# A change to a kernel

A Trainium2 kernel in Tile for eight cores. Each change is traced through the code before it is run; then its result is given, and at the end why.

## The inputs

From the reference program:

~~~python
kernel_name = 'mk_flamingo_gated_d1_seqx_r4_d8b72b'
~~~

The reference program's inputs, by name, type and shape, before any split over the cores:

~~~text
x: bfloat16 [8, 512, 256]
ctx_1024: bfloat16 [8, 1024, 256]
g_xattn: bfloat16 [1]
g_ffn: bfloat16 [1]
L0_xattn_cos: bfloat16 [1024, 32]
L0_xattn_sin: bfloat16 [1024, 32]
L0_xattn_ln_lat_g: bfloat16 [256]
L0_xattn_ln_lat_b: bfloat16 [256]
L0_xattn_ln_ctx_g: bfloat16 [256]
L0_xattn_ln_ctx_b: bfloat16 [256]
L0_xattn_Wq: bfloat16 [256, 1024]
L0_xattn_Wkv: bfloat16 [256, 2048]
L0_xattn_Wo: bfloat16 [1024, 256]
L0_xattn_bo: bfloat16 [256]
L0_ffn_router_w: bfloat16 [64, 256]
L0_ffn_correction_bias: bfloat16 [64]
L0_ffn_up_w: bfloat16 [64, 256, 128]
L0_ffn_down_w: bfloat16 [64, 128, 256]
L0_ffn_shared_up_w: bfloat16 [256, 512]
L0_ffn_shared_down_w: bfloat16 [512, 256]
~~~

## The kernel

This version passes the check below.

~~~python
from contextlib import ExitStack
import concourse.bass as bass
import concourse.tile as tile
from concourse import mybir
from concourse.masks import make_identity
F32 = mybir.dt.float32
BF = mybir.dt.bfloat16
ACT = mybir.ActivationFunctionType
ALU = mybir.AluOpType
AX = mybir.AxisListType
PSUM = bass.MemoryType.PSUM
DRAM = bass.MemoryType.DRAM
CLIP = 11.0
E_LO = 2.789468092868925e-10
EPS = 1e-5
def input_shard_spec():
    b = ("core_a", "core_b", "hbm")
    return {"x": (b, None, None), "ctx_1024": (b, None, None)}
def kernel(tc, ins, outs):
    nc = tc.nc
    V, S, G, T, SY = nc.vector, nc.scalar, nc.gpsimd, nc.tensor, nc.sync
    out = outs[0]
    def after(ins_, dep):
        tc.add_manual_dep(ins_.ins, dep.ins.name,
                          mybir.DependencyInfo(mybir.DependencyClass.Sync, mybir.DependencyReason.DATA),
                          reason="pace the load")
    es = ExitStack()
    con = es.enter_context(tc.tile_pool(name="con", bufs=1))
    pp = es.enter_context(tc.tile_pool(name="pp", bufs=2, space=PSUM))
    dr = es.enter_context(tc.tile_pool(name="dr", bufs=1, space=DRAM))
    eb = ExitStack()
    pb = eb.enter_context(tc.tile_pool(name="pb", bufs=1, side="right"))
    wb = eb.enter_context(tc.tile_pool(name="wb", bufs=2, side="right"))
    ea = ExitStack()
    pa = ea.enter_context(tc.tile_pool(name="pa", bufs=1))
    wa = ea.enter_context(tc.tile_pool(name="wa", bufs=2))
    idf = con.tile([128, 128], F32, name="idf")
    idb = con.tile([128, 128], BF, name="idb")
    make_identity(nc, idf[:])
    G.tensor_copy(idb[:], idf[:])
    mhalf = con.tile([128, 4], F32, name="mhalf")
    V.memset(mhalf[:], -0.5)
    warm = con.tile([128, 2], F32, name="warm")
    S.activation(warm[:], mhalf[:, 0:2], ACT.Exp)
    kT = pb.tile([128, 8, 1024], BF, name="kT")
    zw = kT[:, 0, 0:512]
    V.memset(zw, 0.0)
    sgn = con.tile([128, 1], F32, name="sgn")
    for r in range(4):
        V.memset(sgn[r * 32:(r + 1) * 32, :], -1.0 if r % 2 == 0 else 1.0)
    ctx = pa.tile([128, 8, 256], BF, name="ctx")
    x = pa.tile([128, 4, 256], BF, name="x")
    wkv = pa.tile([128, 2, 2048], BF, name="wkv")
    wq = pa.tile([128, 2, 1024], BF, name="wq")
    wo = con.tile([128, 8, 256], BF, name="wo")
    cs = pa.tile([128, 2, 8, 32], BF, name="cs")
    lnp = pa.tile([128, 4, 2], BF, name="lnp")
    gts = con.tile([128, 2], BF, name="gts")
    bo = pa.tile([128, 256], BF, name="bo")
    rw = con.tile([64, 256], BF, name="rw")
    cbias = con.tile([128, 64], BF, name="cbias")
    upw = con.tile([128, 64, 2, 128], BF, name="upw")
    dnw = con.tile([128, 64, 256], BF, name="dnw")
    suw = con.tile([128, 2, 512], BF, name="suw")
    sdw = con.tile([128, 4, 256], BF, name="sdw")
    cin = ins["ctx_1024"][0, :, :].rearrange("(p i) d -> p i d", i=8)
    for c in range(4):
        SY.dma_start(out=ctx[:, 2 * c:2 * c + 2, :], in_=cin[:, 2 * c:2 * c + 2, :])
    S.dma_start(out=cs[:, 0], in_=ins["L0_xattn_cos"][:, :].rearrange("(p i) d -> p i d", i=8))
    S.dma_start(out=cs[:, 1], in_=ins["L0_xattn_sin"][:, :].rearrange("(p i) d -> p i d", i=8))
    S.dma_start(out=x[:], in_=ins["x"][0, :, :].rearrange("(p i) d -> p i d", i=4))
    for j, nm in enumerate(("ln_ctx_g", "ln_ctx_b", "ln_lat_g", "ln_lat_b")):
        G.dma_start(out=lnp[:, j, :], in_=ins["L0_xattn_" + nm][:].rearrange("(p h) -> p h", h=2))
    wkvv = ins["L0_xattn_Wkv"][:, :].rearrange("(p h) c -> p h c", h=2)
    wqv = ins["L0_xattn_Wq"][:, :].rearrange("(p h) c -> p h c", h=2)
    SY.dma_start(out=wkv[:, :, 0:512], in_=wkvv[:, :, 0:512])
    SY.dma_start(out=wq[:, :, 0:512], in_=wqv[:, :, 0:512])
    SY.dma_start(out=wkv[:, :, 1024:1536], in_=wkvv[:, :, 1024:1536])
    SY.dma_start(out=wkv[:, :, 512:1024], in_=wkvv[:, :, 512:1024])
    SY.dma_start(out=wkv[:, :, 1536:2048], in_=wkvv[:, :, 1536:2048])
    SY.dma_start(out=wq[:, :, 512:1024], in_=wqv[:, :, 512:1024])
    SY.dma_start(out=gts[:, 0:1], in_=ins["g_xattn"][None, :].to_broadcast([128, 1]))
    SY.dma_start(out=gts[:, 1:2], in_=ins["g_ffn"][None, :].to_broadcast([128, 1]))
    SY.dma_start(out=bo[:], in_=ins["L0_xattn_bo"][None, :].to_broadcast([128, 256]))
    def late_loads():
        SY.dma_start(out=cbias[:], in_=ins["L0_ffn_correction_bias"][None, :].to_broadcast([128, 64]))
        SY.dma_start(out=rw[:], in_=ins["L0_ffn_router_w"][:, :])
        SY.dma_start(out=wo[:], in_=ins["L0_xattn_Wo"][:, :].rearrange("(k p) c -> p k c", p=128))
        SY.dma_start(out=suw[:], in_=ins["L0_ffn_shared_up_w"][:, :].rearrange("(p h) c -> p h c", h=2))
        SY.dma_start(out=sdw[:], in_=ins["L0_ffn_shared_down_w"][:, :].rearrange("(k p) c -> p k c", p=128))
    def load_experts(c, dep):
        e0 = c * 8
        a = G.dma_start(out=upw[:, e0:e0 + 8],
                        in_=ins["L0_ffn_up_w"][e0:e0 + 8].rearrange("e (p h) c -> p e h c", h=2))
        b = G.dma_start(out=dnw[:, e0:e0 + 8], in_=ins["L0_ffn_down_w"][e0:e0 + 8].rearrange("e p c -> p e c"))
        after(a, dep)
        after(b, dep)
    from concourse.mybir import EngineType as ET
    es.enter_context(tc.manual_schedule(engines={ET.PE, ET.Activation, ET.DVE}))
    def ln_stats(pool, src, tiles, nm):
        n = len(tiles)
        st = pool.tile([128, n, 6], F32, name=nm + "st")
        mv = pool.tile([128, n, 2], F32, name=nm + "mv")
        for k, i in enumerate(tiles):
            V.bn_stats(st[:, k, :], src[:, i, :])
        for k in range(n):
            V.bn_aggr(mv[:, k, :], st[:, k, :])
        return mv
    ln32 = pa.tile([128, 4, 2], F32, name="ln32")
    chat = pa.tile([128, 8, 256], BF, name="chat")
    ctxT = pa.tile([128, 2, 1024], BF, name="ctxT")
    latT = pa.tile([128, 2, 512], BF, name="latT")
    cs4 = pa.tile([128, 2, 8, 4, 32], BF, name="cs4")
    for c in range(2):
        for r in range(4):
            S.copy(cs4[:, c, :, r, :], cs[:, c])
    csT = pa.tile([128, 2, 1024], BF, name="csT")
    def cs_half(c, half):
        pt = pp.tile([128, 512], BF, name="pt", tag="gen")
        for i in range(4):
            T.transpose(pt[:, i * 128:(i + 1) * 128], cs4[:, c, half * 4 + i].rearrange("p r d -> p (r d)"), idb[:])
        dst = csT[:, c, half * 512:(half + 1) * 512]
        if c == 0:
            S.copy(dst, pt[:])
        else:
            V.tensor_scalar(dst, pt[:], sgn[:, 0:1], None, ALU.mult)
    lst = {}
    def stats(q):
        mv = ln_stats(pa, ctx, (2 * q, 2 * q + 1), f"c{q}")
        ve = pa.tile([128, 2], F32, name=f"cve{q}")
        V.tensor_scalar(ve[:], mv[:, :, 1], EPS, None, ALU.add)
        rs = pa.tile([128, 2], F32, name=f"crs{q}")
        G.tensor_tensor(rs[:], ve[:], mhalf[:, 0:2], ALU.pow)
        lst[q] = (mv, rs)
    def hat(q):
        mv, rs = lst[q]
        for k in range(2):
            i = 2 * q + k
            V.tensor_scalar(chat[:, i, :], ctx[:, i, :], mv[:, k, 0:1], rs[:, k:k + 1], ALU.subtract, ALU.mult)
    def ctx_tr(q):
        pt = pp.tile([128, 2, 256], BF, name="pt", tag="gen")
        for h in range(2):
            for k in range(2):
                T.transpose(pt[:, h, k * 128:(k + 1) * 128], chat[:, 2 * q + k, h::2], idb[:])
        for h in range(2):
            S.activation(ctxT[:, h, q * 256:(q + 1) * 256], pt[:, h, :], ACT.Identity,
                         bias=ln32[:, 1, h:h + 1], scale=ln32[:, 0, h:h + 1])
    xst = {}
    def x_stats():
        mv = ln_stats(pa, x, range(4), "x")
        ve = pa.tile([128, 4], F32, name="xve")
        V.tensor_scalar(ve[:], mv[:, :, 1], 1.0 + EPS, EPS * EPS, ALU.mult, ALU.add)
        rs = pa.tile([128, 4], F32, name="xrs")
        G.tensor_tensor(rs[:], ve[:], mhalf[:], ALU.pow)
        xst[0] = (mv, rs)
    xhat = pa.tile([128, 4, 256], BF, name="xhat")
    def x_hat():
        mv, rs = xst[0]
        for i in range(4):
            V.tensor_scalar(xhat[:, i, :], x[:, i, :], mv[:, i, 0:1], rs[:, i:i + 1], ALU.subtract, ALU.mult)
    def lat_half(h):
        pt = pp.tile([128, 512], BF, name="pt", tag="gen")
        for i in range(4):
            T.transpose(pt[:, i * 128:(i + 1) * 128], xhat[:, i, h::2], idb[:])
        if h == 0:
            S.activation(latT[:, h, :], pt[:], ACT.Identity, bias=ln32[:, 3, h:h + 1], scale=ln32[:, 2, h:h + 1])
        else:
            V.tensor_scalar(latT[:, h, :], pt[:], ln32[:, 2, h:h + 1], ln32[:, 3, h:h + 1], ALU.mult, ALU.add)
    th = con.tile([128, 2], F32, name="th")
    vv = pb.tile([128, 8, 16, 65], BF, name="vv")
    G.memset(vv[:, :, :, 64:65], 1.0)
    qT = pb.tile([128, 8, 512], BF, name="qT")
    attnT = [con.tile([128, 8, 256], BF, name=f"attnT{i}") for i in range(2)]
    rot = [0]
    def ptile(nm):
        rot[0] += 1
        if rot[0] % 3 == 0:
            return pp.tile([128, 512], F32, name=nm, tag="y", bufs=1)
        return pp.tile([128, 512], F32, name=nm, tag="gen")
    def vpiece(c, st):
        pv = ptile("pv")
        for h in range(2):
            T.matmul(pv[:], ctxT[:, h, st * 128:(st + 1) * 128], wkv[:, h, 1024 + c * 512:1024 + (c + 1) * 512],
                     start=(h == 0), stop=(h == 1))
        dst = vv[:, st, c * 8:(c + 1) * 8, 0:64]
        s_ = pv[:].rearrange("p (a b) -> p a b", b=64)
        if st % 2 == 0:
            S.copy(dst, s_)
        else:
            V.tensor_copy(dst, s_)
    krs = {}
    def kpiece(p, c):
        if c == 0:
            krs[p] = wa.tile([128, 1024], BF, name="kr")
        kr = krs[p]
        pk = ptile("pk")
        for h in range(2):
            T.matmul(pk[:], wkv[:, h, p * 128:(p + 1) * 128], ctxT[:, h, c * 512:(c + 1) * 512],
                     start=(h == 0), stop=(h == 1))
        S.copy(kr[:, c * 512:(c + 1) * 512], pk[:])
        if c == 1:
            ks = wa.tile([128, 1024], BF, name="ks")
            krs[p] = (kr, ks)
            for b in range(4):
                o = b ^ 1
                (SY if b % 2 == 0 else G).dma_start(out=ks[b * 32:(b + 1) * 32, :], in_=kr[o * 32:(o + 1) * 32, :])
    def qpiece(p, hf):
        pq = ptile("pq") if hf == 0 else pp.tile([128, 512], F32, name="pq", tag="gen")
        n0 = hf * 256
        for h in range(2):
            T.matmul(pq[:, 0:256], wq[:, h, p * 128:(p + 1) * 128], latT[:, h, n0:n0 + 256], start=(h == 0), stop=(h == 1))
        V.tensor_copy(qT[:, p, n0:n0 + 256], pq[:, 0:256])
    def rope1(p):
        t1 = wa.tile([128, 1024], BF, name="t1")
        dep = V.tensor_tensor(t1[:], krs[p][0][:], csT[:, 0, :], ALU.mult)
        if p >= 2:
            load_experts(p - 2, dep)
        krs[p] = (t1, krs[p][1])
    def rope2(p):
        t1, ks = krs[p]
        t2 = wa.tile([128, 1024], BF, name="t2")
        V.tensor_tensor(t2[:], ks[:], csT[:, 1, :], ALU.mult)
        krs[p] = (t1, t2)
    def rope3(p):
        t1, t2 = krs.pop(p)
        V.tensor_tensor(kT[:, p, :], t1[:], t2[:], ALU.add)
    sc_, pe_, pc_, av_, at_ = {}, {}, {}, {}, {}
    def dec(g):
        return g // 32, (g // 4) % 8, g % 4
    def qk(g):
        hf, p, u = dec(g)
        sc = pp.tile([128, 2, 2, 256], F32, name="sc", tag="sc")
        for s2 in range(2):
            st = 2 * u + s2
            for hh in range(2):
                a = hh * 64
                T.matmul(sc[:, hh, s2, :], kT[a:a + 64, p, st * 128:(st + 1) * 128],
                         qT[a:a + 64, p, hf * 256:hf * 256 + 256], start=True, stop=True)
        pe = wb.tile([128, 2, 2, 256], BF, name="pe", bufs=3)
        S.activation(pe[:], sc[:], ACT.Exp, bias=-CLIP, scale=0.125)
        pe_[g] = pe
    def clip(g):
        pc = wb.tile([128, 2, 2, 256], BF, name="pc", bufs=4)
        V.tensor_scalar(pc[:], pe_.pop(g)[:], 1.0, E_LO, ALU.min, ALU.max)
        pc_[g] = pc
    def avm(g):
        hf, p, u = dec(g)
        if u == 0:
            av_[0] = pp.tile([128, 2, 2, 65], F32, name="av", tag="av", bufs=1)
        av, pc = av_[0], pc_.pop(g)
        for s2 in range(2):
            for hh in range(2):
                for nt in range(2):
                    T.matmul(av[:, hh, nt, :], pc[:, hh, s2, nt * 128:(nt + 1) * 128],
                             vv[:, 2 * u + s2, 2 * p + hh, :], start=(u + s2 + hh + nt == 0),
                             stop=(u == 3 and s2 == 1), skip_group_check=True)
        if u == 3:
            rc = wb.tile([128, 2, 2, 1], F32, name="rc")
            V.reciprocal(rc[:], av[:, :, :, 64:65])
            attn = wb.tile([128, 2, 2, 64], BF, name="attn")
            V.tensor_tensor(attn[:].rearrange("p n h d -> p h n d"), av[:, :, :, 0:64],
                            rc[:].to_broadcast([128, 2, 2, 64]), ALU.mult)
            at_[g] = attn
    def fin(g):
        hf, p, u = dec(g)
        attn = at_.pop(g)
        pt = pp.tile([128, 256], BF, name="pta", tag="gen")
        for nt in range(2):
            T.transpose(pt[:, nt * 128:(nt + 1) * 128], attn[:, nt].rearrange("p h d -> p (h d)"), idb[:])
        V.tensor_copy(attnT[hf][:, p, :], pt[:])
    def spin(n):
        pz = pp.tile([128, 512], F32, name="pz", tag="av", bufs=1)
        for _ in range(n):
            T.matmul(pz[:], zw[:, 0:128], zw, start=True, stop=True)
    spin(9)
    S.copy(ln32[:, 0:2], lnp[:, 0:2])
    stats(0)
    stats(1)
    hat(0)
    ctx_tr(0)
    cs_half(0, 0)
    spin(1)
    stats(2)
    hat(1)
    ctx_tr(1)
    cs_half(0, 1)
    kpiece(0, 0)
    stats(3)
    hat(2)
    spin(1)
    ctx_tr(2)
    hat(3)
    ctx_tr(3)
    spin(2)
    kpiece(0, 1)
    x_stats()
    S.copy(ln32[:, 2:4], lnp[:, 2:4])
    x_hat()
    cs_half(1, 0)
    cs_half(1, 1)
    rope1(0)
    lat_half(0)
    lat_half(1)
    qpiece(0, 0)
    kpiece(1, 0)
    kpiece(1, 1)
    rope2(0)
    rope3(0)
    vpiece(0, 0)
    vpiece(0, 1)
    late_loads()
    S.activation(th[:], gts[:], ACT.Tanh)
    xb = con.tile([128, 4, 256], F32, name="xb")
    def make_xb():
        tbo = pa.tile([128, 256], F32, name="tbo")
        V.tensor_scalar(tbo[:], bo[:], th[:, 0:1], None, ALU.mult)
        dep = V.tensor_tensor(xb[:], x[:], tbo[:].unsqueeze(1).to_broadcast([128, 4, 256]), ALU.add)
        load_experts(6, dep)
        load_experts(7, dep)
    fills = {}
    def put(slot, *fs):
        fills.setdefault(slot, []).extend(fs)
    lates = {}
    def late(slot, *fs):
        lates.setdefault(slot, []).extend(fs)
    put(0, lambda: vpiece(0, 2))
    late(0, lambda: rope1(1))
    late(1, lambda: rope2(1))
    late(2, lambda: rope3(1))
    put(1, lambda: vpiece(0, 3), lambda: kpiece(2, 0))
    put(2, lambda: vpiece(0, 4), lambda: kpiece(2, 1), lambda: qpiece(1, 0))
    late(3, lambda: rope1(2))
    late(5, lambda: rope2(2))
    late(6, lambda: rope3(2))
    put(3, lambda: vpiece(0, 5))
    put(4, lambda: vpiece(0, 6))
    put(5, lambda: vpiece(0, 7), lambda: qpiece(2, 0))
    for p in range(3, 8):
        put(4 * p - 9, lambda p=p: kpiece(p, 0))
        put(4 * p - 8, lambda p=p: kpiece(p, 1))
        put(4 * p - 6, lambda p=p: qpiece(p, 0))
        late(4 * p - 7, lambda p=p: rope1(p))
        late(4 * p - 5, lambda p=p: rope2(p))
        late(4 * p - 4, lambda p=p: rope3(p))
    for i, s0 in enumerate((6, 9, 10, 13, 14, 17, 18, 18)):
        put(s0, lambda i=i: vpiece(1, i))
    for p in range(8):
        put(21 + p + p // 2, lambda p=p: qpiece(p, 1))
    late(27, make_xb)
    x1 = con.tile([128, 4, 256], F32, name="x1")
    rT = con.tile([128, 2, 64], F32, name="rT")
    xTb = [con.tile([128, 2, 256], BF, name=f"xTb{i}") for i in range(2)]
    cBs = {}
    def trans(hf, pool, pf):
        if hf == 0:
            rwf = pf.tile([64, 256], F32, name="rwf")
            V.tensor_copy(rwf[:], rw[:])
            pt = pp.tile([128, 2, 64], F32, name="ptr", tag="gen")
            for h in range(2):
                T.transpose(pt[:, h, :], rwf[:, h::2], idf[0:64, 0:64])
            V.tensor_copy(rT[:], pt[:])
        mv1 = pf.tile([128, 2, 2], F32, name=f"mv1{hf}")
        st1 = pf.tile([128, 2, 6], F32, name=f"st1{hf}")
        vt = pf.tile([128, 2], F32, name=f"vt{hf}")
        frs = pf.tile([128, 2], F32, name=f"frs{hf}")
        po = [None, None]
        def wo_(nt):
            po[nt] = pp.tile([128, 256], F32, name="po", tag="gen")
            for k in range(8):
                T.matmul(po[nt][:], attnT[hf][:, k, nt * 128:(nt + 1) * 128], wo[:, k, :], start=(k == 0), stop=(k == 7))
        def x1_(nt):
            V.scalar_tensor_tensor(x1[:, 2 * hf + nt, :], po[nt][:], th[:, 0:1], xb[:, 2 * hf + nt, :], ALU.mult, ALU.add)
        def bn_(nt):
            V.bn_stats(st1[:, nt, :], x1[:, 2 * hf + nt, :])
        wo_(0)
        yield
        x1_(0)
        wo_(1)
        yield
        bn_(0)
        x1_(1)
        yield
        V.bn_aggr(mv1[:, 0, :], st1[:, 0, :])
        bn_(1)
        V.bn_aggr(mv1[:, 1, :], st1[:, 1, :])
        V.tensor_scalar(vt[:], mv1[:, :, 1], EPS, None, ALU.add)
        G.tensor_tensor(frs[:], vt[:], mhalf[:, 0:2], ALU.pow)
        yield
        yield
        xn = pf.tile([128, 2, 256], F32, name="xn", tag="xn")
        for i in range(2):
            V.tensor_scalar(xn[:, i, :], x1[:, 2 * hf + i, :], mv1[:, i, 0:1], frs[:, i:i + 1],
                            ALU.subtract, ALU.mult)
        yield
        yield
        xTf = pf.tile([128, 2, 256], F32, name="xTf", tag="xTf")
        pt = pp.tile([128, 2, 256], F32, name="ptf", tag="gen")
        for h in range(2):
            for i in range(2):
                T.transpose(pt[:, h, i * 128:(i + 1) * 128], xn[:, i, h::2], idf[:])
        yield
        S.copy(xTf[:], pt[:])
        V.tensor_copy(xTb[hf][:], pt[:])
        yield
        yield
        plg = pp.tile([128, 2, 64], F32, name="plg", tag="gen")
        for i in range(2):
            for h in range(2):
                T.matmul(plg[:, i, :], xTf[:, h, i * 128:(i + 1) * 128], rT[:, h, :], start=(h == 0), stop=(h == 1))
        tl = lambda n, *sh, dt=F32: pf.tile([128, *sh], dt, name=n, tag="r_" + n)
        sco = tl("sco", 2, 64)
        S.activation(sco[:], plg[:], ACT.Exp, scale=-1.0)
        yield
        sfc = tl("sfc", 2, 64)
        V.tensor_scalar(sco[:], sco[:], 1.0, None, ALU.add)
        V.reciprocal(sco[:, 0, :], sco[:, 0, :])
        yield
        V.reciprocal(sco[:, 1, :], sco[:, 1, :])
        V.tensor_tensor(sfc[:], sco[:], cbias[:].unsqueeze(1).to_broadcast([128, 2, 64]), ALU.add)
        yield
        a = sfc[:].rearrange("p i (g e) -> p (i g) e", e=8)
        t8 = tl("t8", 16, 8)
        for k in range(16):
            V.max(t8[:, k, :], a[:, k, :])
            if k % 6 == 5:
                yield
        gs = tl("gs", 2, 8)
        V.tensor_tensor(gs[:].rearrange("p i g -> p (i g)"), t8[:, :, 0], t8[:, :, 1], ALU.add)
        g8 = tl("g8", 2, 8)
        yield
        for i in range(2):
            V.max(g8[:, i, :], gs[:, i, :])
        gm = tl("gm", 2, 8)
        V.tensor_tensor(gm[:], gs[:], g8[:, :, 3:4].to_broadcast([128, 2, 8]), ALU.is_ge)
        yield
        msk = tl("msk", 2, 64)
        V.tensor_tensor(msk[:].rearrange("p i (g e) -> p (i g) e", e=8), a,
                        gm[:].rearrange("p i g -> p (i g)").unsqueeze(2).to_broadcast([128, 16, 8]), ALU.mult)
        m8, rp = tl("m8", 2, 8), tl("rep", 2, 64)
        for i in range(2):
            V.max(m8[:, i, :], msk[:, i, :])
        yield
        for i in range(2):
            V.match_replace(rp[:, i, :], m8[:, i, :], msk[:, i, :], -1e30)
        w = tl("w", 2, 64)
        V.tensor_tensor(w[:], rp[:], msk[:], ALU.is_lt)
        yield
        V.tensor_tensor(w[:], w[:], sco[:], ALU.mult)
        ws = tl("ws", 2)
        V.tensor_reduce(ws[:], w[:], AX.X, ALU.add)
        yield
        V.tensor_scalar(ws[:], ws[:], 1e-20, 0.4, ALU.add, ALU.mult)
        wr = tl("wr", 2, 1)
        V.reciprocal(wr[:, :, 0], ws[:])
        cmb = tl("cmb", 2, 64, dt=BF)
        V.tensor_tensor(cmb[:], w[:], wr[:].to_broadcast([128, 2, 64]), ALU.mult)
        yield
        yield
        pc = pp.tile([64, 256], BF, name="pcT", tag="gen")
        for i in range(2):
            T.transpose(pc[:, i * 128:(i + 1) * 128], cmb[:, i, :], idb[:])
        yield
        cT = con.tile([64, 256], BF, name=f"cT{hf}")
        V.tensor_copy(cT[:], pc[:])
        cd = dr.tile([64, 256], BF, name=f"cd{hf}")
        SY.dma_start(out=cd[:], in_=cT[:])
        cB = pool.tile([128, 64, 256], BF, name=f"cB{hf}")
        cBs[hf] = cB
        for c in range(8):
            SY.dma_start(out=cB[:, c * 8:(c + 1) * 8, :],
                         in_=cd[c * 8:(c + 1) * 8, :].unsqueeze(0).to_broadcast([128, 8, 256]))
    NE = 68
    pools = {}
    class Ffn:
        def __init__(self, t0, nt, steps, ytag, lag):
            self.t0, self.nt, self.blocks, self.lag = t0, nt, steps, lag
            self.y = pp.tile([128, nt, 256], F32, name=f"y{t0}", tag=ytag, bufs=1)
            self.j = 0
            self.hs = {}
        def up(self, j):
            bl, tag, pool = self.blocks[j]
            work = pools[pool]
            n, hf, N = len(bl), self.t0 // 2, self.nt * 128
            n0 = (self.t0 % 2) * 128
            sc = pp.tile([128, n, N], F32, name="u", tag=tag)
            for k, b in enumerate(bl):
                for h in range(2):
                    wt = suw[:, h, b * 128:(b + 1) * 128] if b < 4 else upw[:, b - 4, h, :]
                    T.matmul(sc[:, k, :], wt, xTb[hf][:, h, n0:n0 + N], start=(h == 0), stop=(h == 1))
            r = work.tile([128, n, N], BF, name="r")
            S.activation(r[:], sc[:], ACT.Relu)
            hh = work.tile([128, n, N], BF, name="hh")
            if bl[-1] < 4:
                V.tensor_tensor(hh[:], r[:], r[:], ALU.mult)
            else:
                q = work.tile([128, n, N], BF, name="q")
                if hf == 0 and pool == "g" and j % 2:
                    S.activation(q[:], r[:], ACT.Square)
                else:
                    V.tensor_tensor(q[:], r[:], r[:], ALU.mult)
                V.tensor_tensor(hh[:], q[:], cBs[hf][:, bl[0] - 4:bl[0] - 4 + n, n0:n0 + N], ALU.mult)
            self.hs[j] = hh
        def down(self, j):
            hh = self.hs.pop(j)
            for k, b in enumerate(self.blocks[j][0]):
                wt = sdw[:, b, :] if b < 4 else dnw[:, b - 4, :]
                for i in range(self.nt):
                    T.matmul(self.y[:, i, :], hh[:, k, i * 128:(i + 1) * 128], wt,
                             start=(b == 0 and i == 0), stop=(b == NE - 1), skip_group_check=True)
        def step(self):
            nj = len(self.blocks)
            j = self.j
            if j >= nj + self.lag:
                return False
            if j < nj:
                self.up(j)
            if j >= self.lag:
                self.down(j - self.lag)
            self.j += 1
            return True
        def finish(self):
            while self.step():
                pass
            t0, nt = self.t0, self.nt
            yo = con.tile([128, nt * 256], BF, name=f"yo{t0}")
            V.scalar_tensor_tensor(yo[:], self.y[:].rearrange("p a b -> p (a b)"), th[:, 1:2],
                                   x1[:, t0:t0 + nt, :].rearrange("p a b -> p (a b)"), ALU.mult, ALU.add)
            return yo
    def emit(t0, nt, yo):
        ev = pg.tile([128, 8, nt * 256], BF, name=f"ev{t0}", tag=f"ev{nt}")
        with tc.collective(replica_groups=[list(range(8))], shared_outs=[ev[:]], sems=1) as cc:
            (recv,) = cc.sems
            inc = cc.remote_dma_broadcast_einops(ev[:], yo[:], remote_sem=recv, repeat="R p f -> S p R f")
            cc.wait_inc(recv, inc, acquire=[ev[:]])
        SY.dma_start(out=out[:, :, :].rearrange("r (p i) d -> p r (i d)", i=4)[:, :, t0 * 256:(t0 + nt) * 256],
                     in_=ev[:])
    LAG = 3
    st = {}
    seqA = {}
    for s in (48, 52):
        seqA[s] = 1
    for g in range(64):
        if g == 34:
            ea.close()
            ef = ExitStack()
            pf = ef.enter_context(tc.tile_pool(name="pf", bufs=1, reuse_waits="tile"))
            wf = ef.enter_context(tc.tile_pool(name="wf", bufs=3, reuse_waits="tile"))
            pools["f"] = wf
            st["t"] = trans(0, pf, pf)
        qk(g)
        for f in fills.get(g, ()):
            f()
        if g >= LAG:
            avm(g - LAG)
        if g >= 1:
            clip(g - 1)
        if g % 4 == LAG % 4 and g > 4:
            fin(g - LAG - 1)
        for f in lates.get(g, ()):
            f()
        if g >= 36 and st["t"]:
            next(st["t"], None)
        for _ in range(seqA.get(g, 0)):
            if "f" not in st:
                st["f"] = Ffn(0, 2, [([2 * j, 2 * j + 1], "gen", "f") for j in range(7)]
                              + [([2 * j, 2 * j + 1], "sc", "g") for j in range(7, 34)], "y", 2)
            st["f"].step()
    fA = st["f"]
    clip(63)
    avm(61)
    avm(62)
    avm(63)
    fA.step()
    fin(63)
    eb.close()
    eg = ExitStack()
    pg = eg.enter_context(tc.tile_pool(name="pg", bufs=1, side="right", reuse_waits="tile"))
    wg = eg.enter_context(tc.tile_pool(name="wg", bufs=3, side="right", reuse_waits="tile"))
    pools["g"] = wg
    for _ in trans(1, pg, pf):
        fA.step()
    emit(0, 2, fA.finish())
    bl = [[0, 1, 2, 3]] + [list(range(b, min(b + 8, NE))) for b in range(4, 60, 8)] + [[60, 61, 62, 63], [64, 65], [66, 67]]
    f2 = Ffn(2, 1, [(b, "sc", "g") for b in bl[:-3] + [list(range(60, 68))]], "av", 2)
    emit(2, 1, f2.finish())
    f3 = Ffn(3, 1, [(b, "sc", "g") for b in bl], "y", 2)
    emit(3, 1, f3.finish())
    eg.close()
    ef.close()
    es.close()
~~~

## The check

Each version is built for the chip and then run in the instruction-level simulator with its race detector on. The run must end, and the outputs must be finite and agree with the reference within bounds. A version can fail by a data race, a semaphore race, a deadlock, NaN or inf, wrong values, a read of memory that it has not written, or a refusal by the build. The simulator fills memory that was never written with NaN and refuses most reads of bytes that still belong to an earlier tile. Tile gives a tile its slot at its first write; tiles of one tag take their slots in the order in which the code first writes them, while other ready work may be reordered; a deadlock over slots is found when the kernel is built.

## Change 1, to the kernel above

~~~diff
--- before.py
+++ after.py
@@ -12,11 +12,12 @@
 DRAM = bass.MemoryType.DRAM
 CLIP = 11.0
 E_LO = 2.789468092868925e-10
+R_MAX_BITS = 0x49742400
 EPS = 1e-5
 def input_shard_spec():
     b = ("core_a", "core_b", "hbm")
     return {"x": (b, None, None), "ctx_1024": (b, None, None)}
-def kernel(tc, ins, outs):
+def run(tc, ins, outs, safe, fxp):
     nc = tc.nc
     V, S, G, T, SY = nc.vector, nc.scalar, nc.gpsimd, nc.tensor, nc.sync
     out = outs[0]
@@ -224,7 +225,8 @@
     def rope3(p):
         t1, t2 = krs.pop(p)
         V.tensor_tensor(kT[:, p, :], t1[:], t2[:], ALU.add)
-    sc_, pe_, pc_, av_, at_ = {}, {}, {}, {}, {}
+    rcs = con.tile([128, 2, 8, 2, 2, 1], F32, name="rcs")
+    pe_, pc_, av_, at_ = {}, {}, {}, {}
     def dec(g):
         return g // 32, (g // 4) % 8, g % 4
     def qk(g):
@@ -255,11 +257,11 @@
                              vv[:, 2 * u + s2, 2 * p + hh, :], start=(u + s2 + hh + nt == 0),
                              stop=(u == 3 and s2 == 1), skip_group_check=True)
         if u == 3:
-            rc = wb.tile([128, 2, 2, 1], F32, name="rc")
-            V.reciprocal(rc[:], av[:, :, :, 64:65])
+            rc = rcs[:, hf, p]
+            V.reciprocal(rc, av[:, :, :, 64:65])
             attn = wb.tile([128, 2, 2, 64], BF, name="attn")
             V.tensor_tensor(attn[:].rearrange("p n h d -> p h n d"), av[:, :, :, 0:64],
-                            rc[:].to_broadcast([128, 2, 2, 64]), ALU.mult)
+                            rc.to_broadcast([128, 2, 2, 64]), ALU.mult)
             at_[g] = attn
     def fin(g):
         hf, p, u = dec(g)
@@ -268,6 +270,39 @@
         for nt in range(2):
             T.transpose(pt[:, nt * 128:(nt + 1) * 128], attn[:, nt].rearrange("p h d -> p (h d)"), idb[:])
         V.tensor_copy(attnT[hf][:, p, :], pt[:])
+    def exact(hf):
+        for p in range(8):
+            attn = wb.tile([128, 2, 2, 64], BF, name="attn")
+            for hh in range(2):
+                a = hh * 64
+                for nt in range(2):
+                    n0 = hf * 256 + nt * 128
+                    sc = pp.tile([128, 2, 512], F32, name="sc", tag="sc")
+                    for c in range(2):
+                        T.matmul(sc[:, c, :], qT[a:a + 64, p, n0:n0 + 128], kT[a:a + 64, p, c * 512:(c + 1) * 512],
+                                 start=True, stop=True)
+                    sc1 = sc[:].rearrange("p a b -> p (a b)")
+                    cl = wb.tile([128, 1024], F32, name="cl", bufs=1)
+                    V.tensor_scalar(cl[:], sc1, 8.0 * CLIP, -8.0 * CLIP, ALU.min, ALU.max)
+                    nm = wb.tile([128, 1], F32, name="nm")
+                    V.tensor_reduce(nm[:], cl[:], AX.X, ALU.max)
+                    V.tensor_scalar(nm[:], nm[:], -0.125, None, ALU.mult)
+                    pe = wb.tile([128, 1024], BF, name="pe")
+                    S.activation(pe[:], cl[:], ACT.Exp, bias=nm[:, 0:1], scale=0.125)
+                    pt = pp.tile([128, 1024], BF, name="pt", tag="gen")
+                    for st in range(8):
+                        T.transpose(pt[:, st * 128:(st + 1) * 128], pe[:, st * 128:(st + 1) * 128], idb[:])
+                    pc = wb.tile([128, 1024], BF, name="pc")
+                    V.tensor_copy(pc[:], pt[:])
+                    av = pp.tile([128, 65], F32, name="av", tag="av", bufs=1)
+                    for st in range(8):
+                        T.matmul(av[:], pc[:, st * 128:(st + 1) * 128], vv[:, st, 2 * p + hh, :],
+                                 start=(st == 0), stop=(st == 7))
+                    rr = wb.tile([128, 1], F32, name="rr")
+                    V.reciprocal(rr[:], av[:, 64:65])
+                    V.tensor_scalar(attn[:, nt, hh, :], av[:, 0:64], rr[:, 0:1], None, ALU.mult)
+            at_[hf * 32 + p * 4] = attn
+            fin(hf * 32 + p * 4)
     def spin(n):
         pz = pp.tile([128, 512], F32, name="pz", tag="av", bufs=1)
         for _ in range(n):
@@ -460,7 +495,7 @@
         for i in range(2):
             T.transpose(pc[:, i * 128:(i + 1) * 128], cmb[:, i, :], idb[:])
         yield
-        cT = con.tile([64, 256], BF, name=f"cT{hf}")
+        cT = con.tile([64, 256], BF, name="cT")
         V.tensor_copy(cT[:], pc[:])
         cd = dr.tile([64, 256], BF, name=f"cd{hf}")
         SY.dma_start(out=cd[:], in_=cT[:])
@@ -518,22 +553,57 @@
                 self.down(j - self.lag)
             self.j += 1
             return True
-        def finish(self):
+        def finish(self, flag=False):
             while self.step():
                 pass
             t0, nt = self.t0, self.nt
-            yo = con.tile([128, nt * 256], BF, name=f"yo{t0}")
-            V.scalar_tensor_tensor(yo[:], self.y[:].rearrange("p a b -> p (a b)"), th[:, 1:2],
+            n = nt * 256
+            yo = con.tile([128, n + (2 if flag else 0)], BF, name=f"yo{t0}")
+            V.scalar_tensor_tensor(yo[:, 0:n], self.y[:].rearrange("p a b -> p (a b)"), th[:, 1:2],
                                    x1[:, t0:t0 + nt, :].rearrange("p a b -> p (a b)"), ALU.mult, ALU.add)
+            if flag:
+                V.tensor_reduce(yo[:, n:n + 2].bitcast(F32), rcs[:].rearrange("p a b c d o -> p (a b c d o)"), AX.X,
+                                ALU.max)
             return yo
     def emit(t0, nt, yo):
-        ev = pg.tile([128, 8, nt * 256], BF, name=f"ev{t0}", tag=f"ev{nt}")
+        n = nt * 256
+        w = yo.shape[1]
+        ev = pg.tile([128, 8, w], BF, name=f"ev{t0}", tag=f"ev{nt}")
         with tc.collective(replica_groups=[list(range(8))], shared_outs=[ev[:]], sems=1) as cc:
             (recv,) = cc.sems
             inc = cc.remote_dma_broadcast_einops(ev[:], yo[:], remote_sem=recv, repeat="R p f -> S p R f")
             cc.wait_inc(recv, inc, acquire=[ev[:]])
-        SY.dma_start(out=out[:, :, :].rearrange("r (p i) d -> p r (i d)", i=4)[:, :, t0 * 256:(t0 + nt) * 256],
-                     in_=ev[:])
+        SY.dma_start(out=out[:, :, :].rearrange("r (p i) d -> p r (i d)", i=4)[:, :, t0 * 256:t0 * 256 + n],
+                     in_=ev[:, :, 0:n])
+        return ev
+    def close():
+        eg.close()
+        ef.close()
+        es.close()
+    if safe:
+        for s in sorted(set(fills) | set(lates)):
+            for f in fills.get(s, []) + lates.get(s, []):
+                f()
+        exact(0)
+        exact(1)
+        ea.close()
+        ef = ExitStack()
+        pf = ef.enter_context(tc.tile_pool(name="pf", bufs=1, reuse_waits="tile"))
+        wf = ef.enter_context(tc.tile_pool(name="wf", bufs=3, reuse_waits="tile"))
+        for _ in trans(0, pf, pf):
+            pass
+        eb.close()
+        eg = ExitStack()
+        pg = eg.enter_context(tc.tile_pool(name="pg", bufs=1, side="right", reuse_waits="tile"))
+        wg = eg.enter_context(tc.tile_pool(name="wg", bufs=3, side="right", reuse_waits="tile"))
+        pools["g"] = wg
+        for _ in trans(1, pg, pf):
+            pass
+        for t0 in (0, 2):
+            f = Ffn(t0, 2, [(list(range(b, b + 4)), "sc", "g") for b in range(0, NE, 4)], "y", 1)
+            emit(t0, 2, f.finish())
+        close()
+        return None
     LAG = 3
     st = {}
     seqA = {}
@@ -579,12 +649,27 @@
     pools["g"] = wg
     for _ in trans(1, pg, pf):
         fA.step()
-    emit(0, 2, fA.finish())
+    evA = emit(0, 2, fA.finish(flag=True))
     bl = [[0, 1, 2, 3]] + [list(range(b, min(b + 8, NE))) for b in range(4, 60, 8)] + [[60, 61, 62, 63], [64, 65], [66, 67]]
     f2 = Ffn(2, 1, [(b, "sc", "g") for b in bl[:-3] + [list(range(60, 68))]], "av", 2)
     emit(2, 1, f2.finish())
     f3 = Ffn(3, 1, [(b, "sc", "g") for b in bl], "y", 2)
+    fm = con.tile([128, 1], F32, name="fm")
+    V.tensor_reduce(fm[:], evA[:, :, 512:514].bitcast(F32).rearrange("p a b -> p (a b)"), AX.X, ALU.max)
+    for _ in range(5):
+        f3.step()
+    pt = pp.tile([1, 128], F32, name="ptg", tag="gen")
+    T.transpose(pt[:], fm[:], idf[:])
+    f3.step()
+    fx = fxp.tile([1, 1], F32, name="fx")
+    V.tensor_reduce(fx[:], pt[:], AX.X, ALU.max)
     emit(3, 1, f3.finish())
-    eg.close()
-    ef.close()
-    es.close()
+    close()
+    return fx
+def kernel(tc, ins, outs):
+    nc = tc.nc
+    with tc.tile_pool(name="fxp", bufs=1) as fxp:
+        fx = run(tc, ins, outs, False, fxp)
+        rv = nc.values_load(fx[:].bitcast(mybir.dt.int32), skip_runtime_bounds_check_because="only compared")
+        with tc.If(rv >= R_MAX_BITS):
+            run(tc, ins, outs, True, fxp)
~~~

### Trace

1. The diff in order.
 - `R_MAX_BITS` is added, and `kernel` becomes `run(tc, ins, outs, safe, fxp)`.
 - `rcs` [128,2,8,2,2,1] F32 in `con` replaces the `rc` tiles of `wb`.
 - `exact(hf)` is added: PSUM tags sc, gen, av; `wb` tiles attn, cl, nm, pe, pc, rr.
 - `cT{hf}` becomes one name, `cT`.
 - `finish(flag)` widens `yo0` to 514 columns and puts an F32 maximum in the last two.
 - `emit` sizes `ev` from `yo.shape[1]`, stores only the first n columns and returns `ev`.
 - A `safe` branch, `close()`, and the tail with `fm`, `ptg` and `fx` are added.
 - The new `kernel` adds pool `fxp`, `values_load` and a `tc.If` around a second `run`.

2. Space in the first phase, in bytes per partition, with 32-byte padding.
 - `con` before: idf 512, idb 256, three small tiles 96, wo 4096, gts 32, rw 512, cbias 128, upw and dnw 65536, suw and sdw 4096, th 32, attnT 8192, xb and x1 8192, rT 512, xTb 2048, cT 1024, yo 2048. Total 97312.
 - After: cT −512, rcs +256, yo0 +32, fm +32. Total 97120.
 - `pb` is 16384+16640+8192 = 41216.
 - `wb` loses rc: 6144+8192+1024 = 15360.
 - `pa` is about 42368 and `wa` 16384.
 - The sum is 212448, plus 32 for `fx`: 212480, against about 208 KiB (the Trainium skill's SBUF page: 224 KiB less 16 KiB of scratch). The passing code summed to 212704. It fits.

3. Space in the later phase.
 - `pf` is about 41856 and `wf` 9216.
 - `pg` is 32768+8224+4096 = 45088, and `wg` is 9·2048 = 18432.
 - With `con` and `fxp` the total is 211744, under about 208 KiB.
 - In the safe run, `wb` holds attn 1024, cl 4096, nm 64, pe 4096, pc 4096, rr 64 = 13440, below 15360. There `pg` has one ev tag of 8192, and `wg` holds [128,4,256] BF = 2048 a tile, again 18432. Both fit.

4. PSUM. The budget is sc 2·2 banks, gen 2, y 1, av 1, which is 8. New shapes: `sc` [128,2,512] F32 is 4096 bytes, two banks; `pt` [128,1024] BF is 2048, one bank; `av` [128,65] F32 is 260; `ptg` uses 512 bytes; safe `u` [128,4,256] F32 is 4096. No tag grows, and each matmul output stays inside one bank.

5. `rcs` coverage. Is every element written before `V.tensor_reduce(yo[:, n:n + 2].bitcast(F32), rcs...)`? `avm` writes `rcs[:, hf, p]` at u==3: g=3 gives (0,0), g=31 gives (0,7), g=35 gives (1,0), g=63 gives (1,7). That is 16 slices of 4, all 64 columns. `avm(63)` precedes `fA.finish(flag=True)`, both on DVE, with Tile tracking the dependency. `rc` is an AP of [128,2,2,1], so `.to_broadcast` gets the shape it had. In the safe run `rcs` is neither written nor read, since `avm` is not called there and `flag` is False.

6. `cT` with one slot. The hf=1 copy must wait for the hf=0 DMA `SY.dma_start(out=cd[:], in_=cT[:])`. That DMA needs only the first copy and no later DVE work. No cycle.

7. The flag's bytes. `yo0` has 514 BF columns; column 512 is byte 1024, 4-aligned, and row pitch 1028 is divisible by 4. In `ev` the flag of row r sits at 1028r+1024, also aligned, and the F32 view has step 257. `.rearrange("p a b -> p (a b)")` merges a dim of 8 with one of size 1, so there is a regular answer of step 257; whether the builder accepts this merge is not printed. `scalar_tensor_tensor` writes columns 0..511 and the reduce writes 512..513, so the broadcast of `yo[:]` reads no unwritten byte.

8. Can the flag look like NaN? The broadcast carries the F32 as two bf16 halves. The low half is arbitrary mantissa bits, with an all-ones exponent field in about 1 of 256 values. Over 128 partitions on 8 cores some such patterns are likely. No arithmetic reads those halves as bf16: `fm` reads an F32 view, and the store takes `ev[:, :, 0:n]`. A plain DMA moves bytes, so the value survives. A simulator that tested DMA payloads for finiteness by the tile's dtype would object; the printed check does not settle that. This remains a real risk.

9. The fast path's tail. `fm` [128,1] is transposed with `idf` [128,128] into [1,128] F32: K=128, M=1, dtypes agree. DVE reads `ptg` from PSUM as its only tensor input, and writes `fx` in SBUF. `fm` stands in DVE order before f3's elementwise work and waits for core A-blocks from all eight cores. Those sends depend on `yo0`, written earlier on each core, and f2's work is also earlier. No core's send needs a later f3 instruction, so no cycle. `ptg` takes a gen slot last used in `trans(1)`, whose readers come earlier.

10. `evA` lifetime. Tag `ev2` gets only one tile in the fast run; `emit(2,1)` and `emit(3,1)` use `ev1`. `evA` is not overwritten before `fm`. It is acquired by `cc.wait_inc(recv, inc, acquire=[ev[:]])`, which orders the later read.

11. The branch. 0x49742400 is 1e6 in F32, and positive floats order like their integers. The largest reciprocal possible is 1/(1024·2.79e-10), about 3.5e6. With scores near 0 the row sum is about 1024·1.67e-5 = 0.017, a reciprocal near 59. The branch is taken only when a row's sum is under 1e-6, which ordinary normalized inputs should not give. All cores compare the same maximum over 8 flags and 128 partitions, so they would agree. `fx` lives in `fxp`, opened outside `run`, and survives `close()`.

12. The safe body is still built. Fills and lates run in slot order, as in the fast loop, so `kpiece`, `rope1`, `rope2`, `rope3` keep their `wa` order. `make_xb` at slot 27 is included. In `exact`, q is [64,128] and k [64,512] at the same start partition; the product fills [128,512]. cl, nm, pe, pt, pc, av are each written before being read, and each single-slot tile (cl, av) frees through earlier program-order work. `at_[hf*32+p*4]` decodes to (hf, p) in `fin`. All four (nt, hh) quarters of `attn` are written first.

13. Safe FFN: blocks of 4 cover 0..67 in 17 steps. The cB slice starts at b−4, with 4 experts. y opens at b==0, i==0 and closes at 67. Both emits share tag `ev2`, like the fast path's `ev1` pair. `wf` is opened but has no tile there, and a collective and `manual_schedule` sit inside `tc.If`; the builder's treatment of those is not printed.

14. Weighing. Space, slots, indices and initialization all close. The riskiest new access is the flag travelling as bf16 halves through `ev`; it closes on `evA[:, :, 512:514].bitcast(F32)`, which restores the word. The open risks are a finiteness test on that payload first in weight, then a build refusal around the conditional body. Neither follows from the printed lines, so a pass is the forecast.

Verdict before the run: it passes the check (chance of passing: 66 in 100).

### Result

The version produced NaN or inf.

~~~text
concourse.bass_interp.WorkerFailure: Worker process crashed during simulation: 5 (exit code 1)
Worker 5 raised bass_rust.NonfiniteError: yo0_2620 has 1 nan elements, 0.0015199416342412452%
~~~

## Trying a fix

Step 8 found it. `yo0` holds 128·514 = 65792 BF elements, and one is the message's 0.00152 percent: on worker 5 one half of an F32 flag reads as bf16 NaN. The flag must travel as finite bf16, with the threshold lowered to its bf16 truncation so that no row escapes.

~~~diff
--- before.py
+++ after.py
@@ -13,5 +13,5 @@
 CLIP = 11.0
 E_LO = 2.789468092868925e-10
-R_MAX_BITS = 0x49742400
+R_MAX_BITS = 0x49740000
 EPS = 1e-5
 def input_shard_spec():
@@ -563,6 +563,7 @@
                                    x1[:, t0:t0 + nt, :].rearrange("p a b -> p (a b)"), ALU.mult, ALU.add)
             if flag:
-                V.tensor_reduce(yo[:, n:n + 2].bitcast(F32), rcs[:].rearrange("p a b c d o -> p (a b c d o)"), AX.X,
-                                ALU.max)
+                rm = con.tile([128, 1], F32, name="rm")
+                V.tensor_reduce(rm[:], rcs[:].rearrange("p a b c d o -> p (a b c d o)"), AX.X, ALU.max)
+                V.tensor_copy(yo[:, n:n + 2], rm[:].to_broadcast([128, 2]))
             return yo
     def emit(t0, nt, yo):
@@ -656,5 +657,5 @@
     f3 = Ffn(3, 1, [(b, "sc", "g") for b in bl], "y", 2)
     fm = con.tile([128, 1], F32, name="fm")
-    V.tensor_reduce(fm[:], evA[:, :, 512:514].bitcast(F32).rearrange("p a b -> p (a b)"), AX.X, ALU.max)
+    V.tensor_reduce(fm[:], evA[:, :, 512], AX.X, ALU.max)
     for _ in range(5):
         f3.step()
~~~

Both flag columns now hold a rounded finite positive value, and `fm` reads one of them per core as BF. Rounding is monotone and 0x49740000 is itself a bf16 value, so every maximum of at least 1e6 still triggers the branch. `rm` adds 32 bytes, for 212512 of about 208 KiB. The build already accepted the conditional body. The untested tail, with its transpose, `values_load` and branch, may hide a second fault, but a pass is likelier. Chance of passing: 77 in 100.

The patched version passed the check.

The pass confirms that the NaN in `yo0` is gone; the patched version was not run on a chip. The patch removes what the check reported: both flag columns hold real bf16 values. On a chip the unpatched flag would have arrived intact, so this serves the check and mends no wrong result there. The flag did not have to become bf16: a float32 tile of its own would also keep the rule, with its own broadcast. It gives up exactness near the threshold, so with rounding to nearest a maximum from about 997376 up can also start the safe run. The result does not show that the safe branch was ever taken, and no run tested the threshold hunk alone.

## Why change 1 failed

The rule is that what a push broadcast reads through a `BF` view, as here `yo[:]`, is tested for finiteness as `BF`; the element count in the message bears this out. A `bitcast` at the writer or at the receiver does not change how that read of `yo[:]` is tested. The low half of a float32 word is arbitrary mantissa bits, and 254 of its 65536 patterns are bf16 NaN. Before the change `yo` held only bf16 results.

On a chip only the checker objects: the broadcast is a push of bytes, `fm` reads the float32 view, and the output store takes `ev[:, :, 0:n]`.

The trace in hindsight. Step 8 found the mechanism. It said of a dtype-based test that "the printed check does not settle that". The check lists "NaN or inf" as a failure without limiting it to the outputs, so an intermediate tile could not be ruled out. Step 8's own estimate, about 1 in 256 over 128 partitions and 8 cores, gives about four such halves per run, so a test at the tile's dtype would very probably meet one.

Step 14 gave this risk the most weight, yet closed it on `evA[:, :, 512:514].bitcast(F32)`. That line restores the word only at the receiver, and says nothing of what the tile holds at the sender.

Change 1 was built and reached the simulator, so the build questions left open in steps 7 and 13 did not decide the case. The patched version no longer contains the merge of step 7.

To carry over. When a change stores a float32 word in a bf16 tile through `bitcast` and a bf16 view then reads it, as the broadcast of `yo[:]` does, read the whole contents of that view as bf16, whichever view wrote them: the low half can be a NaN pattern, and the expected count is worth working out for the number of partitions and cores.
